# A change to a kernel

A Trainium2 kernel in raw Bass. Each change is traced through the code before it is run; then its result is given, and at the end why.

## The inputs

From the reference program:

~~~python
kernel_name = 'mk_conv_seq_d2_conv_nhwc256_r4_bc0e19'
~~~

The reference program's inputs, by name, type and shape:

~~~text
x: float32 [16, 56, 56, 64]
L0_conv_gamma: float32 [64]
L0_conv_beta: float32 [64]
L1_conv_n1_g: float32 [64]
L1_conv_n1_b: float32 [64]
L1_conv_n2_g: float32 [64]
L1_conv_n2_b: float32 [64]
L1_conv_w1: float32 [2, 8, 8, 8]
L1_conv_b1: float32 [2, 8, 8]
L1_conv_w2: float32 [2, 8, 8, 8]
L1_conv_b2: float32 [2, 8, 8]
L1_conv_mw1: float32 [64, 256]
L1_conv_mb1: float32 [256]
L1_conv_mw2: float32 [256, 64]
L1_conv_mb2: float32 [64]
~~~

## The kernel

This version passes the check below. Parts that the changes do not touch are left out, as marked.

~~~python
from contextlib import ExitStack
import numpy as np
import concourse.bass as bass
from concourse import mybir
F32 = mybir.dt.float32
F32R = mybir.dt.float32r
I32 = mybir.dt.int32
ALU = mybir.AluOpType
ACT = mybir.ActivationFunctionType
AX_X = mybir.AxisListType.X
B, H, W, C = 16, 56, 56, 64
N_TOK = B * H * W
# ... lines 13 to 80 left out
        return {"n2": BANK_X, "mlp": (BANK_M, 2)[what[1] % 2], "out": 1}[what[0]]
    return BANK_X if i == PAIRS - 2 and what == ("out", SLICES - 2) else BANK_M
class MlpChunks:
    def __init__(self, i):
        self.order = mlp_order(i)
        self.at = {what: k for k, what in enumerate(self.order)}
        self.bank = [mlp_bank(i, what) for what in self.order]
        self.before = before_in_bank(self.bank)
        self.act_done = {what: n + 1 for n, what in enumerate(what for what in self.order if what[0] != "out")}
CH_MLP = [MlpChunks(i) for i in range(PAIRS)]
C_CHUNKS = len(CH_MLP[0].order)
C_ACT, C_DVE = len(CH_MLP[0].act_done), SLICES
def out_done(s):
    return s + 1
CONST_COLS = {"ident": 128, "below": C, "minus": C, "f1": 2 * KR, "f2": 4 * KF, "invw": 112, "invh": 2 * ROWS,
              "mask1": 256, "mask2": 128}
PARAM_COLS = {"w1": 512, "w2": 256, "mw1": HID, "mw2": 2 * C, "beta": C, "g1": C, "b1": C, "mb2": 1,
              "fb2": 128, "gamma": 1, "g2": 1, "b2": 1, "fb1": 2, "mb1": 2, "g1c": 2, "b1c": 2}
def offsets(cols):
    at, out = 0, {}
    for name, n in cols.items():
        out[name] = (at, at + n)
        at += n
    return out, at
def build(nc, x, consts, params, out):
    c_at, c_n = offsets(CONST_COLS)
    p_at, p_n = offsets(PARAM_COLS)
    x_v = x.rearrange("(t b) h w c -> t (b h) (w c)", b=2)
    out_v = out.rearrange("(t b) h w c -> t (b h) (w c)", b=2)
    with ExitStack() as ctx:
        def sb(name, shape, dtype=F32):
            return ctx.enter_context(nc.sbuf_tensor(name, shape, dtype))
        def sem(name):
            return ctx.enter_context(nc.semaphore(name))
        cst = sb("cst", [128, c_n])
        prm = sb("prm", [128, p_n])
        def cc(name, rows=128):
            return cst[0:rows, c_at[name][0]:c_at[name][1]]
        def pp(name, rows=128):
            return prm[0:rows, p_at[name][0]:p_at[name][1]]
        ident = cc("ident")
        wy = sb("wy", [128, 128])
        w1s = sb("w1s", [128, 512])
        w2s = sb("w2s", [128, 256])
        mw1s = sb("mw1s", [128, HID])
        hbias = sb("hbias", [128, 2])
        b1_dc = sb("b1_dc", [128, 2])
        negm = sb("negm", [128, 1])
        CW = 130
        xin = sb("xin", [ROWS, FREE])
        ybuf = sb("ybuf", [ROWS, FREE])
        hbuf = sb("hbuf", [ROWS, WP * CW])
        rbuf = sb("rbuf", [ROWS, WP * CW])
        fbuf = sb("fbuf", [ROWS, FREE])
        n2 = sb("n2", [ROWS, FREE])
        xT = sb("xT", [128, WP * ROWS])
        u_r = sb("u_r", [128, CH * 2 * KR])
        p_y = sb("p_y", [128, CH * 128])
        o_g = sb("o_g", [128, 2 * KF * KR + C - KR])
        n2T = sb("n2T", [128, 2, 4 * ROWS])
        hid = sb("hid", [HH, 2, 2, 2, 4 * ROWS])
        mlp_t = sb("mlp_t", [128, 4 * ROWS])
        oslice = sb("oslice", [ROWS, 2, SW * C])
        layer2 = sb("layer2", [128, L2_BUFS, 512])
        clamped = sb("clamped", [128, L2_BUFS, 512])
        stats = sb("stats", [ROWS, W, 6])
        small = sb("small", [ROWS, 10, W])
        psum = ctx.enter_context(nc.psum_tensor("psum", [128, 8, 512], F32))
        s_ident, s_cst, s_prm, s_x = sem("s_ident"), sem("s_cst"), sem("s_prm"), [sem(f"s_x{j}") for j in range(4)]
        s_ones, s_pilot, s_pilot_sb = sem("s_ones"), sem("s_pilot"), sem("s_pilot_sb")
        s_cent, s_gram = sem("s_cent"), sem("s_gram")
# ... lines 152 to 158 stand in the diff
        row_ps = psum[0:1, 6, 64:64 + C]
        outer_ps = psum[0:C, 7, 256:256 + C]
        mcol_ps = psum[:, 7, 320:321]
        rowk_ps = [psum[0:C, 5 + j, 0:C + 1] for j in range(2)]
        wt_ps = psum[0:C, 7, 0:C]
        hb_ps = psum[:, BANK_M, 0:2]
        mwm_ps = psum[:, BANK_M, 128:128 + HID]
        pilot = sb("pilot", [128, C])
        pilot_w = sb("pilot_w", [ROWS, 128])
        gtmp = sb("gtmp", [C, C + 1])
        eps_i = sb("eps_i", [C, C])
        one_row = sb("one_row", [1, ROWS])
        beta_row = sb("beta_row", [1, C])
        elim = sb("elim", [C, 2, 2 * C])
        ahead_v = sb("ahead_v", [C, 2])
        pivot_inv = sb("pivot_inv", [C, 2])
        mult = sb("mult", [C, 2])
        rowd = sb("rowd", [1, 4 * C])
        scol = sb("scol", [C, 4])
        ediag = sb("ediag", [C, C])
        DV_IDENT = 3
        DV_GRAM = DV_IDENT + 3
# ... lines 181 to 187 stand in the diff
        xbuf = [xin, ybuf, fbuf, n2]
        cent = [hbuf, rbuf]
        x_in, pe_a, pe_b, pe_c = sem("x_in"), sem("pe_a"), sem("pe_b"), sem("pe_c")
        a_act, whitened = sem("a_act"), sem("whitened")
        b_act, b_dve = sem("b_act"), sem("b_dve")
        c_act, c_dve = sem("c_act"), sem("c_dve")
        ln_step = [sem("ln1_step"), sem("ln2_step")]
        norm1_step = sem("norm1_step")
        r_begun, h0_scaled, p_first, h_scaled = sem("r_begun"), sem("h0_scaled"), sem("p_first"), sem("h_scaled")
        shrunk, y_ready = sem("shrunk"), sem("y_ready")
        h_ready, r_ready = sem("h_ready"), sem("r_ready")
        n2_ready = sem("n2_ready")
        stored = [sem("stored0"), sem("stored1")]
        bank = [psum[:, j, :] for j in range(8)]
        u_v = u_r[0:ROWS, :].rearrange("p (m j) -> p m j", j=CH)
        g_v = u_r[:, 0:FREE].rearrange("p (m h w j) -> p m h w j", m=2, h=2, w=W)
        p_v = p_y[:, 0:2 * 2 * SPEC].rearrange("p (s h k w) -> p s h k w", s=2, h=2, k=KF)
        o_v = o_g[:, 0:2 * 2 * SPEC].rearrange("p (h k s w) -> p h s k w", h=2, s=2, k=KF)
        y_v = p_y[:].rearrange("p (c m) -> p c m", m=128)
        y_w = p_y[:].rearrange("p (h j m) -> p h j m", h=2, j=CH)[:, :, :, 0:KR].rearrange("p h j (b k) -> p h k b j", b=2)
        h_nat = hbuf[:, 0:FREE]
        rf = [rbuf[:, 0:FREE], fbuf[:]]
        h_w = h_nat.rearrange("p (j m) -> p j m", j=CH)
        h_tok = h_nat.rearrange("p (j w h) -> p w j h", j=CH, h=2)
        def quarter(q, cols):
            return slice(q * WP // 4 * cols, (q + 1) * WP // 4 * cols)
        def bc(ap2, n):
            return ap2.unsqueeze(2).broadcast_to((ROWS, n, C))
        def row(name, n):
            return pp(name, ROWS).unsqueeze(1).broadcast_to((ROWS, n, C))
        def half_h(k):
            return h_nat.rearrange("p (j w h) -> p j w h", j=CH, h=2)[:, :, k * WP:(k + 1) * WP, :]
        def row_h(name):
            return pp(name, ROWS).rearrange("p (j h) -> p j h", h=2).unsqueeze(2).broadcast_to((ROWS, CH, WP, 2))
        def layer_1_parts(k):
            part, half, b = k // 4, k // 2 % 2, k % 2
            a, z = L1_PARTS[part]
            t = bank[B_BANK[L1 + k]][:, 0:(z - a) * KF]
            return [(o_v[C * b:C * b + C, half, s, a:z, :], t[C * s:C * s + C, :].rearrange("p (k w) -> p k w", w=KF),
                     pp("fb1")[C * s:C * s + C, half:half + 1]) for s in range(2)]
        with nc.Block() as block:
            @block.sync
            def _(sp):
                def load_for_covariance():
                    for q in range(4):
                        sp.dma_start(xin[:, quarter(q, 2 * C)], x_v[0][:, quarter(q, 2 * C)]).then_inc(s_first[q], 16)
                    sp.dma_start(beta_row[:], params[0:1, p_at["beta"][0]:p_at["beta"][1]]).then_inc(s_beta, 16)
                    for t in range(1, PAIRS - 1):
                        if t >= 4:
                            sp.wait_ge(s_cent, t - 3)
                        sp.dma_start(xbuf[t % 4][:], x_v[t]).then_inc(s_x[t % 4], 16)
                        if t == 3:
                            sp.dma_start(cst[:, 0:c_at["f1"][0]], consts[:, 0:c_at["f1"][0]]).then_inc(s_ident, 16)
                    sp.wait_ge(s_cent, PAIRS - 4)
                    for q in range(4):
                        cols = quarter(q, 2 * C)
                        sp.dma_start(xbuf[3][:, cols], x_v[PAIRS - 1][:, cols]).then_inc(s_last[q], 16)
                    sp.wait_ge(s_gram, PAIRS)
                    sp.dma_start(prm[:], params).then_inc(s_prm, 16)
                    sp.dma_start(cst[:, c_at["f1"][0]:c_n], consts[:, c_at["f1"][0]:c_n]).then_inc(s_cst, 16)
                def load(p):
                    src = x_v[ORDER[p]]
                    sp.dma_start(xin[:], src).then_inc(x_in, 16)
                def store(p, s):
                    sp.wait_ge(c_dve, p * C_DVE + out_done(s))
                    o = out_v[ORDER[p]]
                    sp.dma_start(o[:, s * SW * C:(s + 1) * SW * C], oslice[:, s % 2, :]).then_inc(stored[s % 2], 16)
                load_for_covariance()
                sp.wait_ge(pe_a, 7)
                load(1)
                sp.wait_ge(pe_a, A_CHUNKS + 7)
                load(2)
                for i in range(1, PAIRS - 2):
                    sp.wait_ge(pe_a, (i + 1) * A_CHUNKS + 7)
                    load(i + 2)
                    for s in range(SLICES):
                        store(i - 1, s)
                for p in range(PAIRS - 3, PAIRS):
                    for s in range(SLICES):
                        store(p, s)
                sp.wait_ge(stored[0], 16 * 4 * PAIRS)
                sp.wait_ge(stored[1], 16 * 3 * PAIRS)
            @block.gpsimd
            def _(pool):
                nc.gpsimd.memset(pilot_w[:], 1.0 / ROWS).then_inc(s_ones, 1)
                for t in cent:
                    nc.gpsimd.memset(t[:].rearrange("p (w k) -> p w k", k=CW)[:, :, 0:CW:CW - 1], 1.0).then_inc(s_ones, 1)
                nc.gpsimd.memset(one_row[:], 1.0).then_inc(s_ones, 1)
                nc.gpsimd.memset(wy[:], 0.0).then_inc(s_ones, 1)
                nc.gpsimd.memset(o_g[:], 0.0).then_inc(s_ones, 1)
                nc.gpsimd.memset(p_y[:], 0.0).then_inc(s_ones, 1)
                nc.gpsimd.memset(u_r[:], 0.0).then_inc(s_ones, 1)
                y4 = ybuf[:].rearrange("p (w j h) -> p w j h", j=CH, h=2)
                r4 = [t.rearrange("p (w j h) -> p w j h", j=CH, h=2) for t in rf]
                def scale_and_bias(i):
                    h4 = h_nat.rearrange("p (j w h) -> p j w h", j=CH, h=2)
                    g, b = (pp(name, ROWS).rearrange("p (j h) -> p j h", h=2).unsqueeze(2).broadcast_to((ROWS, CH, W, 2))
                            for name in ("g1", "b1"))
                    pool.wait_ge(norm1_step, 4 * i + 4)
                    nc.gpsimd.tensor_tensor(h4, h4, g, ALU.mult).then_inc(h_scaled, 1)
                    pool.wait_ge(h_scaled, i)
                    nc.gpsimd.tensor_tensor(h4, h4, b, ALU.add).then_inc(h_ready, 1)
                def first_residual():
                    h4 = h_nat.rearrange("p (j w h) -> p j w h", j=CH, h=2)
                    y3, r3 = (t.rearrange("p (w c) -> p w c", c=C) for t in (ybuf[:], rf[0]))
                    pool.wait_ge(norm1_step, 4)
                    nc.gpsimd.tensor_tensor(r3, y3, row("b1", W), ALU.add).then_inc(r_begun, 1)
                    pool.wait_ge(pe_b, S2)
                    nc.gpsimd.tensor_tensor(h4, h4, pp("g1", ROWS).rearrange("p (j h) -> p j h", h=2).unsqueeze(2)
                                            .broadcast_to((ROWS, CH, W, 2)), ALU.mult).then_inc(h0_scaled, 1)
                    pool.wait_ge(r_begun, 1)
                    pool.wait_ge(h0_scaled, 1)
                    nc.gpsimd.tensor_tensor(r4[0], r4[0], h_tok, ALU.add).then_inc(r_ready, 1)
                def residual(i):
                    pool.wait_ge(h_ready, i)
                    for k in range(2):
                        ws = slice(k * WP, (k + 1) * WP)
                        if i > 1:
                            pool.wait_ge(c_dve, (i - 2) * C_DVE + out_done(3 + 3 * k))
                        nc.gpsimd.tensor_tensor(r4[i % 2][:, ws], h_tok[:, ws], y4[:, ws], ALU.add).then_inc(r_ready, 1)
                def shrunk_sum(i):
                    for c in range(8):
                        half, k = c // 4, c % 4
                        n = L2_KH[k] * C
                        pool.wait_ge(shrunk, i * 8 + c + 1)
# ... lines 313 to 318 stand in the diff
                scale_and_bias(1)
                residual(1)
                for i in range(1, PAIRS - 1):
                    shrunk_sum(i)
                    scale_and_bias(i + 1)
                    residual(i + 1)
                shrunk_sum(PAIRS - 1)
            @block.vector
            def _(dve):
                def rsqrt_newton(r, v, t, link):
                    link(nc.vector.tensor_scalar(r.bitcast(I32), v.bitcast(I32), -0.5, RSQRT_GUESS, ALU.mult, ALU.add))
                    for _ in range(3):
                        link(nc.vector.tensor_tensor(t, r, r, ALU.mult))
                        link(nc.vector.scalar_tensor_tensor(t, v, -0.5, t, ALU.mult, ALU.mult))
                        link(nc.vector.scalar_tensor_tensor(r, t, 1.5, r, ALU.add, ALU.mult))
                def covariance_and_factor():
                    count = [0]
                    def link(ins, wait=True):
                        ins.then_inc(s_dve, 1)
                        count[0] += 1
                        if wait:
                            dve.wait_ge(s_dve, count[0])
                    dve.wait_ge(s_pilot, 1)
                    nc.vector.tensor_copy(pilot[:], pil).then_inc(s_pilot_sb, 1)
                    dve.wait_ge(s_pilot_sb, 1)
                    dve.wait_ge(s_ones, 3)
                    def centred(t, cols_out, cols_in):
                        n = (cols_in.stop - cols_in.start) // (2 * C)
                        return nc.vector.tensor_tensor(
                            cent[t % 2][:, cols_out].rearrange("p (w k) -> p w k", k=CW)[:, :, 1:1 + 2 * C].rearrange("p w (t c) -> p w t c", t=2),
                            xbuf[t % 4][:, cols_in].rearrange("p (w t c) -> p w t c", t=2, c=C),
                            pilot[0:ROWS, :].unsqueeze(1).unsqueeze(1).broadcast_to((ROWS, n, 2, C)),
                            ALU.subtract)
                    def centre(t):
                        dve.wait_ge(s_x[t % 4], 16 * (t // 4) + (0 if t % 4 == 0 else 16))
                        if t >= 2:
                            dve.wait_ge(s_gram, t - 1)
                        centred(t, slice(0, WP * CW), slice(0, FREE)).then_inc(s_cent, 1)
                    for q in range(4):
                        if q > 0:
                            dve.wait_ge(s_first[q], 16)
                        centred(0, quarter(q, CW), quarter(q, 2 * C)).then_inc(s_cent_part if q < 3 else s_cent, 1)
                    for t in range(1, PAIRS - 1):
                        centre(t)
                    dve.wait_ge(s_ident, 16)
                    link(nc.vector.tensor_copy(elim[:, 0, C:2 * C], ident[0:C, 0:C]), wait=False)
                    link(nc.vector.tensor_copy(elim[:, 1, C:2 * C], ident[0:C, 0:C]), wait=False)
                    link(nc.vector.tensor_scalar(eps_i[:], ident[0:C, 0:C], EPS_COV, None, ALU.mult))
                    assert count[0] == DV_IDENT
                    dve.wait_ge(s_gram, PAIRS - 2)
                    for q in range(4):
                        dve.wait_ge(s_last[q], 16)
                        centred(PAIRS - 1, quarter(q, CW), quarter(q, 2 * C)).then_inc(s_cent_part if q < 3 else s_cent, 1)
                    dve.wait_ge(s_gram, PAIRS)
                    link(nc.vector.tensor_copy(gtmp[:], gram[C:2 * C, C + 1:CW]))
                    link(nc.vector.tensor_tensor(gtmp[:, C:C + 1], gram[0:C, 0:1], gtmp[:, C:C + 1], ALU.add), wait=False)
                    link(nc.vector.tensor_tensor(gtmp[:, 0:C], gram[0:C, 1:C + 1], gtmp[:, 0:C], ALU.add))
                    assert count[0] == DV_GRAM
                    dve.wait_ge(s_pe, 1)
                    link(nc.vector.tensor_scalar(rowd[:, 0:C], row_ps, 1.0 / N_TOK, None, ALU.mult))
                    assert count[0] == DV_ROW
                    link(nc.vector.scalar_tensor_tensor(
                        rowd[:, 2 * C:3 * C], pilot[0:1, :], -1.0, rowd[:, 0:C], ALU.mult, ALU.subtract))
                    link(nc.vector.tensor_copy(rowd[:, 3 * C:4 * C], rowd[:, 2 * C:3 * C]), wait=False)
                    assert count[0] == DV_NEG
                    dve.wait_ge(s_pe, 2)
                    link(nc.vector.scalar_tensor_tensor(
                        gtmp[:, 0:C], outer_ps, -float(N_TOK), gtmp[:, 0:C], ALU.mult, ALU.add))
                    link(nc.vector.scalar_tensor_tensor(
                        elim[:, 0, 0:C], gtmp[:, 0:C], (1.0 - EPS_COV) / (N_TOK - 1.0), eps_i[:], ALU.mult, ALU.add))
                    assert count[0] == DV_COV
                    for k in range(C - 1):
                        now, row_k = elim[:, k % 2, :], rowk_ps[k % 2]
                        dve.wait_ge(s_pe, 2 + k + 1)
                        inv = pivot_inv[:, k % 2:k % 2 + 1]
                        link(nc.vector.reciprocal(inv, row_k[:, 0:1]))
                        if k < C - 2:
# ... lines 396 to 404 stand in the diff
                    assert count[0] == DV_ELIM
                    dve.wait_ge(s_dve, DV_ELIM)
                    for j in range(2):
                        link(nc.vector.tensor_tensor(ediag[:, j::2], elim[:, j, j:C:2], ident[0:C, j:C:2], ALU.mult))
                    link(nc.vector.reduce_sum(scol[:, 1:2], ediag[:], AX_X))
                    assert count[0] == DV_DIAG
                    rsqrt_newton(scol[:, 2:3], scol[:, 1:2], scol[:, 0:1], link)
                    dve.wait_ge(s_prm, 16)
                    link(nc.vector.tensor_tensor(scol[:, 3:4], scol[:, 2:3], pp("gamma", C), ALU.mult))
                    link(nc.vector.tensor_scalar(ediag[:], elim[:, (C - 1) % 2, C:2 * C], scol[:, 3:4], None, ALU.mult))
                    assert count[0] == DV_W
                    dve.wait_ge(s_pe, 2 + C - 1 + 1)
                    dve.wait_ge(s_ones, MEMSETS)
                    for v in range(2):
                        link(nc.vector.tensor_copy(
                            wy[C * v:C * v + C, C * v:C * v + C].rearrange("p (j h) -> p h j", h=2),
                            wt_ps.rearrange("p (h j) -> p h j", h=2)))
                    assert count[0] == DV_WY
                def folded_weights():
                    dve.wait_ge(s_mlp_ps, 2)
                    nc.vector.tensor_tensor(hbias[:], hb_ps, pp("mb1"), ALU.add).then_inc(s_mlp, 1)
                    nc.vector.scalar_tensor_tensor(mw1s[:], mwm_ps, -float(ROWS) / C, mw1s[:], ALU.mult, ALU.add).then_inc(s_mlp, 1)
                def masked_weights():
                    dve.wait_ge(s_cst, 16)
                    for s in range(2):
                        for h in range(2):
                            cols = slice(256 * s + 128 * h, 256 * s + 128 * h + 128)
                            nc.vector.tensor_tensor(w1s[:, cols], pp("w1")[:, cols], cc("mask1")[:, 128 * s:128 * s + 128],
                                                    ALU.mult).then_inc(s_masked, 1)
                    for h in range(2):
                        nc.vector.tensor_tensor(w2s[:, 128 * h:128 * h + 128], pp("w2")[:, 128 * h:128 * h + 128], cc("mask2"),
                                                ALU.mult).then_inc(s_masked, 1)
                LN_LINKS = (17, 15)
                def stat_w(src, ws):
                    for w in ws:
                        last = nc.vector.bn_stats(stats[:, w, :], src[:, w * C:(w + 1) * C])
                    return last
                def mean_rstd(i, ln, half=None):
                    count = [1]
                    ws = slice(0, W) if half is None else slice(WP * half, WP * half + WP)
                    def link(ins):
                        ins.then_inc(ln_step[ln], 1)
                        count[0] += 1
                        return count[0]
                    def need(n):
                        dve.wait_ge(ln_step[ln], i * LN_LINKS[ln] + n + (LN_LINKS[ln] if half == 1 else 0))
                    need(1)
                    me, ve, mo, vo = (stats[:, ws, j] for j in (1, 2, 4, 5))
                    mean, dev, var, rstd, t = (small[:, 5 * ln + j, ws] for j in range(5))
                    a = link(nc.vector.tensor_tensor(dev, me, mo, ALU.subtract))
                    link(nc.vector.scalar_tensor_tensor(var, ve, C * EPS_LN, vo, ALU.add, ALU.add))
                    if ln == 0:
                        b = link(nc.vector.tensor_tensor(mean, me, mo, ALU.add))
                    need(a)
                    a = link(nc.vector.scalar_tensor_tensor(dev, dev, 0.25, dev, ALU.mult, ALU.mult))
                    if ln == 0:
                        need(b)
                        link(nc.vector.tensor_scalar(mean, mean, 0.5, None, ALU.mult))
                    need(a)
                    need(link(nc.vector.scalar_tensor_tensor(var, var, 1.0 / C, dev, ALU.mult, ALU.add)))
                    rsqrt_newton(rstd, var, t, lambda ins: need(link(ins)))
                    assert count[0] == LN_LINKS[ln]
                def norm_count(i, n):
                    return i * 4 + n
                def half_w(t, k):
                    return t[:, k * WP * C:(k + 1) * WP * C].rearrange("p (w c) -> p w c", c=C)
                def multiply_rstd(i, k):
                    nc.vector.tensor_tensor(half_w(n2, k), half_w(rf[i % 2], k), bc(small[:, 8, k * WP:(k + 1) * WP], WP),
                                            ALU.mult).then_inc(n2_ready, 1)
                def ln1_stats(i, parts):
                    dve.wait_ge(whitened, (i + 1) * 7)
# ... lines 476 to 486 left out
                def ln1_rstd(i, k):
                    dve.wait_ge(norm1_step, norm_count(i, 2 * k + 1))
                    nc.vector.tensor_tensor(half_h(k), half_h(k),
                                            small[:, 3, k * WP:(k + 1) * WP].unsqueeze(1).unsqueeze(3).broadcast_to((ROWS, CH, WP, 2)),
                                            ALU.mult).then_inc(norm1_step, 1)
# ... lines 492 to 497 left out
                def ev_whiten(i, ks):
# ... lines 499 to 502 left out
                    for k in ks:
                        dve.wait_ge(pe_a, i * A_CHUNKS + 7 + k + 1)
                        nc.vector.tensor_tensor(
                            ybuf[:, k * 512:(k + 1) * 512].rearrange("p (w c) -> p w c", c=C),
                            bank[WHITEN[k]][0:ROWS, :].rearrange("p (w c) -> p w c", c=C),
# ... lines 508 to 514 left out
                def ev_layer_2(i, cs):
                    for c in cs:
# ... lines 517 to 521 left out
                        nc.vector.tensor_tensor(
                            layer2[:, c % L2_BUFS, 0:n].rearrange("p (k m) -> p k m", m=C),
                            bank[B_BANK[L2 + c]][:, 0:n].rearrange("p (k m) -> p k m", m=C),
# ... lines 525 to 529 left out
                def ev_mlp(i, s):
# ... lines 531 to 535 left out
                    nc.vector.tensor_tensor(
                        oslice[:, s % 2, :].rearrange("p (w h j) -> p w h j", h=2, j=CH),
                        bank[CH_MLP[i].bank[k]][0:ROWS, :].rearrange("p (w h j) -> p w h j", h=2, j=CH),
                        rf[i % 2][:, s * SW * C:(s + 1) * SW * C].rearrange("p (w j h) -> p w h j", h=2, j=CH),
                        ALU.add).then_inc(c_dve, 1)
                def ev_inv_h(i, ks):
                    for k in ks:
# ... lines 543 to 547 left out
                        nc.vector.tensor_tensor(r, bank[B_BANK[FIN + k]][0:ROWS, 0:7 * C].rearrange("p (w j) -> p w j", w=WP),
# ... lines 549 to 606 left out
                def first_h():
                    for k in range(7):
                        dve.wait_ge(whitened, k + 1)
                        last = stat_w(ybuf, range(8 * k, 8 * k + 8))
                    last.then_inc(ln_step[0], 1)
                    mean_rstd(0, 0)
                    late, early = slice(Y0_DVE, W), slice(0, Y0_DVE)
                    nc.vector.scalar_tensor_tensor(small[:, 4, late], small[:, 0, late], -1.0, small[:, 3, late],
                                                   ALU.mult, ALU.mult).then_inc(h0_shift, 1)
                    y4 = ybuf[:].rearrange("p (w j h) -> p w j h", j=CH, h=2)
                    mean, rstd = (small[:, j, early].unsqueeze(2).unsqueeze(2).broadcast_to((ROWS, Y0_DVE, CH, 2)) for j in (0, 3))
                    nc.vector.tensor_tensor(h_tok[:, early], y4[:, early], mean, ALU.subtract).then_inc(h0_sub, 1)
                    dve.wait_ge(h0_sub, 1)
                    nc.vector.tensor_tensor(h_tok[:, early], h_tok[:, early], rstd, ALU.mult).then_inc(norm1_step, 2)
                    masked_weights()
                covariance_and_factor()
                first_h()
                step(0, True, False)
                for i in range(1, PAIRS - 1):
                    step(i, True, True)
                step(PAIRS - 1, False, True)
                last_mlp(PAIRS - 1)
            @block.tensor
            def _(pe):
                def covariance():
                    pe.wait_ge(s_ones, 1)
                    pe.wait_ge(s_first[0], 16)
                    nc.tensor.matmul(pil, pilot_w[:], xin[:, 0:C], start=True, stop=True).then_inc(s_pilot, 1)
                    def gram_tile(t):
                        for w in range(WP):
                            if t in (0, PAIRS - 1) and w % 7 == 0 and w < 21:
                                pe.wait_ge(s_cent_part, w // 7 + (1 if t == 0 else 4))
                            if w == (21 if t in (0, PAIRS - 1) else 0):
                                pe.wait_ge(s_cent, t + 1)
                            pair = cent[t % 2][:, w * CW:w * CW + CW]
                            if t < WIDE:
                                last = nc.tensor.matmul(gram, pair[:, 1:1 + 2 * C], pair, start=(t == 0 and w == 0), stop=False,
                                                        skip_group_check=True)
                                continue
                            for v in range(2):
                                cols = slice(v * (C + 1), (v + 1) * (C + 1))
                                last = nc.tensor.matmul(gram[C * v:C * v + C, cols], pair[:, 1 + C * v:1 + C * v + C], pair[:, cols],
                                                        start=False, stop=False, skip_group_check=True)
                        last.then_inc(s_gram, 1)
                    for t in range(PAIRS):
                        gram_tile(t)
                        if t == 0:
                            pe.wait_ge(s_beta, 16)
                            pe.wait_ge(s_ones, MEMSETS)
                            for k in range(5):
                                beta_rows(k)
                        if 4 <= t < PAIRS - 1:
                            transpose_x(0, ((0, 1, 2), (3, 4), (5, 6))[t - 4])
                    pe.wait_ge(s_ident, 16)
                    pe.wait_ge(a_act, 7)
                    pe.wait_ge(s_dve, DV_GRAM - 1)
                    nc.tensor.matmul(row_ps, gtmp[:, C:C + 1], ident[0:C, 0:C], start=True, stop=True).then_inc(s_pe, 1)
                    pe.wait_ge(s_dve, DV_ROW)
                    nc.tensor.matmul(outer_ps, rowd[:, 0:C], rowd[:, 0:C], start=True, stop=True).then_inc(s_pe, 1)
                def mean_column():
                    pe.wait_ge(s_dve, DV_COV)
                    nc.tensor.matmul(mcol_ps, rowd[:, 2 * C:4 * C], ident[0:1, 0:1], start=True, stop=True).then_inc(s_negm, 1)
                def beta_rows(k):
                    nc.tensor.matmul(bank[FIRST_WHITEN[k]][0:ROWS, :], one_row[:],
                                     beta_row[:].unsqueeze(1).broadcast_to((1, 8, C)), start=True, stop=False,
                                     skip_group_check=True)
                def folded_weights():
                    pe.wait_ge(s_mw1, 1)
                    pe.wait_ge(a_act, 2 * 7)
                    for m in range(2):
                        last = nc.tensor.matmul(hb_ps[:, m:m + 1], pp("mw1", C)[:, HH * m:HH * m + HH], pp("b2", C),
# ... lines 678 to 697 stand in the diff
                    pe.wait_ge(s_negm, 2)
                    pe.wait_ge(s_dve, DV_W)
                    nc.tensor.transpose(wt_ps, ediag[:], ident[0:C, 0:C]).then_inc(s_pe, 1)
                def free_b(i, k):
                    j, earlier = B_BEFORE[k]
                    if earlier:
                        if B_BANK[k] >= BANK_HID and i > 1:
                            pe.wait_ge(c_act, (i - 2) * C_ACT + CH_MLP[i - 2].act_done["hid", SLICES - 1, 1, 1])
                        if i == 0:
                            return bank[B_BANK[k]]
                        i = i - 1
                    if "act" in B_READERS[j]:
                        pe.wait_ge(b_act, i * B_ACT + b_done("act", j))
                    if "dve" in B_READERS[j]:
                        pe.wait_ge(b_dve, i * B_DVE + b_done("dve", j))
                    return bank[B_BANK[k]]
                def free_c(i, what):
                    mine = CH_MLP[i]
                    j, earlier = mine.before[mine.at[what]]
                    if not earlier:
                        if mine.order[j][0] == "out":
                            pe.wait_ge(c_dve, i * C_DVE + out_done(mine.order[j][1]))
                        else:
                            pe.wait_ge(c_act, i * C_ACT + mine.act_done[mine.order[j]])
                    elif what[0] == "hid" and last_pair(i):
                        pe.wait_ge(c_act, (i - 1) * C_ACT + CH_MLP[i - 1].act_done["hid", SLICES - 1, what[2], what[3]])
                    elif what[0] == "n2" and last_pair(i):
                        pe.wait_ge(c_dve, (i - 1) * C_DVE + out_done(SLICES - 2))
                    elif i > 0:
                        pe.wait_ge(c_act, i * C_ACT)
                        pe.wait_ge(c_dve, i * C_DVE)
                        if last_pair(i):
                            pe.wait_ge(b_dve, PAIRS * B_DVE)
                    return bank[mine.bank[mine.at[what]]]
                def transpose_x(i, ks):
                    if 0 in ks:
                        pe.wait_ge(*((x_in, 16 * i) if i > 0 else (s_x[0], 16)))
                    for k in ks:
                        if i == 0:
                            if k == 1:
                                pe.wait_ge(s_pilot_sb, 1)
                            if k > 1:
                                pe.wait_ge(a_act, k - 1)
                        elif i == 1:
                            pe.wait_ge(*((whitened, 1 + 3 * k) if k < 2 else (a_act, 7 + k - 1)))
                        elif k > 0:
                            pe.wait_ge(a_act, i * 7 + k)
                        elif i > 1:
                            pe.wait_ge(whitened, (i - 1) * 7 + 5)
                        t = bank[x_bank(i, k)]
                        for j in range(4):
                            w = 4 * k + j
                            last = nc.tensor.transpose(t[:, j * ROWS:(j + 1) * ROWS], xin[:, w * 128:w * 128 + 128],
                                                       ident[0:ROWS, 0:ROWS])
                        last.then_inc(pe_a, 1)
                def whiten(i, ks):
                    pe.wait_ge(*((a_act, i * 7 + 7) if i > 0 else (x0_ready, 1)))
                    for k in ks:
                        if i > 0 and 0 < k < 5:
                            pe.wait_ge(whitened, i * 7 + k)
                        t = bank[(WHITEN if i > 0 else FIRST_WHITEN)[k]]
                        for j in range(4):
                            w = 4 * k + j
                            last = nc.tensor.matmul(t[0:ROWS, j * 128:(j + 1) * 128], xT[:, w * ROWS:(w + 1) * ROWS],
                                                    wy[:], start=(i > 0), stop=True, skip_group_check=(i == 0))
                        last.then_inc(pe_a, 1)
                def dft_h(i):
                    if i == 0:
                        pe.wait_ge(norm1_step, 4)
                    else:
                        pe.wait_ge(h_ready, i)
                    for k in range(8):
# ... lines 770 to 774 left out
                        for j in range(4):
                            last = nc.tensor.matmul(t[0:ROWS, j * 2 * KR:(j + 1) * 2 * KR], h_w[:, 4 * k + j, :],
                                                    cc("f1", ROWS), start=True, stop=True)
                        last.then_inc(pe_b, 1)
                def dft_w(i):
                    pe.wait_ge(b_act, i * B_ACT + b_done("act", S2 - 1))
                    for k in range(8):
                        t = free_b(i, S2 + k)
                        for j in range(min(4, KF - 4 * k)):
                            last = nc.tensor.matmul(t[:, j * 4 * KF:(j + 1) * 4 * KF], u_r[0:ROWS, (4 * k + j) * 128:(4 * k + j + 1) * 128],
                                                    cc("f2", ROWS), start=True, stop=True)
                        last.then_inc(pe_b, 1)
                def layer_1(i):
                    if i == 0:
                        pe.wait_ge(s_masked, 6)
# ... lines 790 to 814 left out
                def inv_w(i, ks):
                    for k in ks:
                        pe.wait_ge(y_ready, i * 8 + 4 * (k // 4) + 4)
                        t = free_b(i, INVW + k)
                        for j in range(4):
                            last = nc.tensor.matmul(t[:, j * 112:j * 112 + 112], y_v[:, 4 * k + j, :], cc("invw"),
                                                    start=True, stop=True)
                        last.then_inc(pe_b, 1)
                def inv_h(i, k):
# ... lines 824 to 826 left out
                    for m in range(2):
                        g = g_v[:, m, h, q * WP:(q + 1) * WP, :].rearrange("p w j -> p (w j)")
                        for d in range(2):
                            rows = slice(C * d, C * d + KR)
                            one = nc.tensor.matmul(t[d][0:ROWS, 0:7 * C], cc("invh")[rows, ROWS * m:ROWS * m + ROWS], g[rows],
# ... lines 832 to 834 left out
                def transpose_n(i, s):
# ... lines 836 to 840 left out
                    for j in range(4):
                        w = 4 * s + j
                        last = nc.tensor.transpose(t[:, j * ROWS:(j + 1) * ROWS], n2[:, w * 128:w * 128 + 128],
                                                   ident[0:ROWS, 0:ROWS])
# ... lines 845 to 859 left out
                def turn_out(i, s):
                    t = free_c(i, ("out", s))
                    pe.wait_ge(c_act, i * C_ACT + CH_MLP[i].act_done["mlp", s])
                    for w in range(SW // 2):
                        last = nc.tensor.transpose(t[0:ROWS, w * 128:w * 128 + 128],
                                                   mlp_t[:, w * ROWS:(w + 1) * ROWS], ident)
# ... lines 866 to 953 left out
                pe.wait_ge(s_dve, DV_WY)
# ... lines 955 to 964 left out
            def _(act):
                def ev_x(i, ks):
                    for k in ks:
                        act.wait_ge(pe_a, i * A_CHUNKS + k + 1)
                        nc.scalar.activation(xT[:, k * 4 * ROWS:(k + 1) * 4 * ROWS], bank[x_bank(i, k)][:, 0:4 * ROWS],
                                             ACT.Identity, bias=negm[:]).then_inc(a_act, 1)
                def ev_dft_h(i):
                    for k in range(8):
# ... lines 973 to 975 left out
                        nc.scalar.copy(u_v[:, :, 4 * k:4 * k + 4],
                                       bank[B_BANK[S1 + k]][0:ROWS, 0:8 * KR].rearrange("p (j m) -> p m j", j=4)
                                       ).then_inc(b_act, 1)
                def scaled_dft_w(k, n):
                    t = bank[B_BANK[S2 + k]][:, 0:n * 4 * KF].rearrange("p (k s h w) -> p s h k w", s=2, h=2, w=KF)
# ... lines 981 to 991 left out
                def ev_dft_w(i):
                    for k in range(8):
# ... lines 994 to 998 left out
                        t = bank[B_BANK[S2 + k]][:, 0:n * 4 * KF].rearrange("p (k m w) -> p m k w", m=4, w=KF)
# ... lines 1000 to 1007 left out
                def ev_inv_w(i, ks):
                    for k in ks:
                        act.wait_ge(pe_b, i * B_CHUNKS + INVW + k + 1)
                        nc.scalar.copy(g_v[:, :, k // 4, :, 4 * (k % 4):4 * (k % 4) + 4],
                                       bank[B_BANK[INVW + k]][:, 0:448].rearrange("p (j w m) -> p m w j", j=4, m=2)).then_inc(b_act, 1)
                def ev_n2(i, s):
# ... lines 1014 to 1017 left out
                    nc.scalar.copy(n2T[:, s % 2, :], bank[CH_MLP[i].bank[k]][:, 0:4 * ROWS]).then_inc(c_act, 1)
                def gelu(i, s, m):
                    for v in range(2):
                        k = CH_MLP[i].at["hid", s, m, v]
                        act.wait_ge(pe_c, i * C_CHUNKS + k + 1)
                        nc.scalar.activation(hid[:, s % 2, m, v, :], bank[CH_MLP[i].bank[k]][:, 0:4 * ROWS], ACT.Gelu,
                                             bias=hbias[:, m:m + 1]).then_inc(c_act, 1)
                def ev_mlp_t(i, s):
# ... lines 1026 to 1029 left out
                    nc.scalar.activation(mlp_t[:], bank[CH_MLP[i].bank[k]][:, 0:4 * ROWS], ACT.Identity,
# ... lines 1031 to 1079 left out
                for k in range(7):
                    act.wait_ge(pe_a, k + 1)
                    nc.scalar.copy(xT[:, k * 4 * ROWS:(k + 1) * 4 * ROWS], bank[x_bank(0, k)][:, 0:4 * ROWS]).then_inc(a_act, 1)
                act.wait_ge(s_negm, 1)
                nc.scalar.copy(negm[:], mcol_ps).then_inc(s_negm, 1)
                act.wait_ge(s_negm, 2)
                act.wait_ge(a_act, 7)
                nc.scalar.activation(xT[:], xT[:], ACT.Identity, bias=negm[:]).then_inc(x0_ready, 1)
                act.wait_ge(s_prm, 16)
                nc.scalar.activation(mw1s[:], pp("mw1"), ACT.Identity, scale=pp("g2")).then_inc(s_mw1, 1)
                nc.scalar.activation(b1_dc[:], pp("b1c"), ACT.Identity, scale=float(W)).then_inc(s_b1, 1)
                act.wait_ge(s_ones, MEMSETS)
                act.wait_ge(s_b1, 1)
                for k in range(7):
                    act.wait_ge(pe_a, 7 + k + 1)
                    nc.scalar.copy(ybuf[:, k * 512:(k + 1) * 512], bank[FIRST_WHITEN[k]][0:ROWS, :]).then_inc(whitened, 1)
# ... lines 1096 to 1103 left out
                act.wait_ge(s_mlp, 2)
# ... lines 1105 to 1114 left out
def constants():
# ... lines 1116 to 1133 left out
    inv = np.zeros((2, 64, W, 2))
    for s, sign in enumerate((1.0, -1.0)):
        rows = slice(KF * s, KF * s + KF)
        inv[0, rows, :, 0] = (wk * cos).T
        inv[0, rows, :, 1] = sign * (wk * sin).T
        inv[1, rows, :, 0] = -(wk * sin).T
        inv[1, rows, :, 1] = sign * (wk * cos).T
    put("invw", inv.reshape(128, -1))
# ... lines 1142 to 1162 left out
    put("below", -np.tril(np.ones((C, C)), -1))
    put("minus", -np.eye(C))
    put("ident", np.eye(128))
# ... lines 1166 to 1225 left out
~~~

## The check

Each version is built for the chip and then run in the instruction-level simulator with its race detector on. The run must end, and the outputs must be finite and agree with the reference within bounds. A version can fail by a data race, a semaphore race, a deadlock, NaN or inf, wrong values, a read of memory that it has not written, or a refusal by the build. The simulator fills memory that was never written with NaN and refuses most reads of bytes that still belong to an earlier tile. The race detector takes semaphore waits and drains, with what follows from them, as order. Queue order serves between TensorE's matmuls and transposes, except in the row-tile case below; on another engine it does not order a compute instruction's write after an earlier compute instruction's read, whatever the distance. It also counts as data races, when nothing orders them, two engines on one PSUM bank and 32-partition quadrant, reads included; two matmuls from different row tiles of one tiling mode into one bank and quadrant; and two Pool instructions in which different Q7 cores both read or both write the same 16 partitions, the cores being counted from each operand's start partition. A wait on an engine's compute instruction covers its earlier compute instructions. Most reads of SBUF or PSUM bytes last written under another tensor's name are refused, padding included.

## Change 1, to the kernel above

~~~diff
--- before.py
+++ after.py
@@ -152,7 +152,7 @@
         s_first, s_cent_part = [sem(f"s_first{q}") for q in range(4)], sem("s_cent_part")
         s_last = [sem(f"s_last{q}") for q in range(4)]
         s_dve, s_pe = sem("s_dve"), sem("s_pe")
-        s_negm, s_mw1, s_b1, s_beta, x0_ready, s_mlp_ps, s_mlp, s_masked = (sem(n) for n in ("s_negm", "s_mw1", "s_b1", "s_beta", "x0_ready", "s_mlp_ps", "s_mlp", "s_masked"))
+        s_negm, s_mw1, s_b1, s_beta, x0_ready, s_mlp_ps, s_mlp, s_masked, s_mult = (sem(n) for n in ("s_negm", "s_mw1", "s_b1", "s_beta", "x0_ready", "s_mlp_ps", "s_mlp", "s_masked", "s_mult"))
         h0_shift, h0_sub = sem("h0_shift"), sem("h0_sub")
         gram = psum[:, 7, 0:CW]
         pil = psum[:, 6, 0:C]
@@ -181,7 +181,7 @@
         DV_ROW = DV_GRAM + 1
         DV_NEG = DV_ROW + 2
         DV_COV = DV_NEG + 2
-        DV_ELIM = DV_COV + 4 * (C - 1) - 1
+        DV_ELIM = DV_COV + 3 * (C - 1) - 1
         DV_DIAG = DV_ELIM + 3
         DV_W = DV_DIAG + 1 + 3 * 3 + 2
         DV_WY = DV_W + 2
@@ -313,6 +313,14 @@
                         yk = y_w[:, half, 8 * k:8 * k + L2_KH[k]]
                         a, b = (m[:, c % L2_BUFS, 0:n].rearrange("p (k b j) -> p k b j", b=2, j=CH) for m in (layer2, clamped))
                         nc.gpsimd.tensor_tensor(yk, a, b, ALU.subtract).then_inc(y_ready, 1)
+                def multipliers():
+                    pool.wait_ge(s_ident, 16)
+                    for k in range(C - 1):
+                        pool.wait_ge(s_dve, DV_COV + 3 * k + 1)
+                        nc.gpsimd.scalar_tensor_tensor(
+                            mult[:, k % 2:k % 2 + 1], elim[:, k % 2, k:k + 1], pivot_inv[:, k % 2:k % 2 + 1],
+                            cc("below", C)[:, k:k + 1], ALU.mult, ALU.mult).then_inc(s_mult, 1)
+                multipliers()
                 pool.wait_ge(s_prm, 16)
                 first_residual()
                 shrunk_sum(0)
@@ -396,9 +404,7 @@
                             link(nc.vector.scalar_tensor_tensor(
                                 ahead_v[:, k % 2:k % 2 + 1], row_k[:, 1:2], inv, cc("minus", C)[:, k:k + 1],
                                 ALU.mult, ALU.mult), wait=False)
-                        link(nc.vector.scalar_tensor_tensor(
-                            mult[:, k % 2:k % 2 + 1], now[:, k:k + 1], inv, cc("below", C)[:, k:k + 1],
-                            ALU.mult, ALU.mult))
+                        dve.wait_ge(s_mult, k + 1)
                         link(nc.vector.scalar_tensor_tensor(
                             elim[:, (k + 1) % 2, k + 1:k + 1 + C], row_k[:, 1:C + 1], mult[:, k % 2:k % 2 + 1],
                             now[:, k + 1:k + 1 + C], ALU.mult, ALU.add), wait=False)
@@ -678,20 +684,28 @@
                                                 start=True, stop=True)
                     last.then_inc(s_mlp_ps, 1)
                     nc.tensor.matmul(mwm_ps, pilot_w[0:C, :], mw1s[0:C, :], start=True, stop=True).then_inc(s_mlp_ps, 1)
+                def keep_clock(n):
+                    nc.tensor.matmul(bank[7][C:2 * C, 128:128 + n], ident[C:2 * C, C:2 * C], ident[C:2 * C, 0:n], start=True, stop=True)
                 def factor():
                     for k in range(C - 1):
                         j = max(k - 1, 0)
                         rows = elim[:, j % 2, k:k + C + 1]
-                        pe.wait_ge(s_dve, DV_COV + 4 * j)
+                        pe.wait_ge(s_dve, DV_COV + 3 * j)
                         one = nc.tensor.matmul(rowk_ps[k % 2], ident[0:C, k:k + 1].broadcast_to((C, C)), rows,
                                                start=True, stop=(k == 0))
+                        if k > 2:
+                            keep_clock(64)
                         if k > 0:
-                            pe.wait_ge(s_dve, DV_COV + 4 * j + 2)
+                            pe.wait_ge(s_dve, DV_COV + 3 * j + 2)
                             one = nc.tensor.matmul(rowk_ps[k % 2], ahead_v[:, j % 2:j % 2 + 1].broadcast_to((C, C)),
                                                    rows, start=False, stop=True)
                         one.then_inc(s_pe, 1)
                         if k == 0:
                             mean_column()
+                        if k == 2:
+                            pe.wait_ge(s_negm, 2)
+                        if k >= 2:
+                            keep_clock(128)
                     pe.wait_ge(s_dve, DV_ELIM)
                     for k in (5, 6):
                         beta_rows(k)
~~~

### Trace

1. The diff, hunk by hunk.
   - New semaphore `s_mult`: nine targets, nine names.
   - `DV_ELIM` uses `3 * (C - 1) - 1` in place of 4.
   - Pool gains `multipliers()`, called before `pool.wait_ge(s_prm, 16)`. It reads `elim`, `pivot_inv`, `below`, and writes `mult`.
   - VectorE loses the `mult` instruction and its wait, and gains `dve.wait_ge(s_mult, k + 1)`.
   - TensorE waits use 3 per trip. `keep_clock` writes bank 7, partitions 64:128, columns 128:128+n, and `s_negm` is awaited at k = 2.

2. Do the counts match? C is 64, so k runs 0 to 62. Each trip links the reciprocal, `ahead_v` (only if k < 62) and the `elim` update.
   - Trip 0 gives DV_COV+1, +2, +3.
   - Trip 30 gives +91, +92, +93.
   - Trip 62 gives +187, +188.
   - `DV_ELIM` is DV_COV + 189 - 1 = +188, so the assert holds, and the later constants build on it.

3. Do TensorE's waits name the right links? At k = 31, j = 30. `DV_COV + 3 * j` is +90, the update of trip 29, which wrote `elim[:, 0, ...]`, and j % 2 = 0. `DV_COV + 3 * j + 2` is +92, `ahead_v` of trip 30. At k = 1, the waits are +0 and +2: the covariance and the first `ahead_v`. At k = 62, j = 61 they are +183 and +185, both reached. Every count agrees.

4. Is the Pool instruction legal? All operands are [64, 1] float32 in SBUF at partition 0: `elim[:, k % 2, k:k + 1]`, the pointer scalar `pivot_inv`, and `cc("below", C)`. No PSUM operand is among them, which is what the Trainium skill's PSUM page forbids to GpSimd. The skill does not say whether this operation exists on Pool in particular. Nothing printed refuses it; some doubt stays.

5. Are the operands written before Pool reads them? `below` lies in `cst` before `f1`, loaded under `s_ident`, and Pool waits for 16. `pivot_inv` at trip k is link +3k+1, exactly the awaited value. Column k of `elim[:, k % 2]` is written by the update of trip k-1, which covers columns k to k+63 and is link +3k. The wait on +3k+1 covers that earlier VectorE instruction. For k = 0 the writer is `DV_COV`.

6. Can a buffer be rewritten too early?
   - `mult[:, 0]`: Pool writes it at k = 0 and again at k = 2, after +7. The VectorE reader is link +3, earlier than +7, so it is covered.
   - `pivot_inv[:, 0]`: rewritten by the reciprocal of trip 2, after VectorE passed `s_mult` 2, which covers Pool's trip-0 read.
   - `elim[:, 0]`: read by Pool at trip 0 and rewritten by the update of trip 1 after `s_mult` 2.
   - The update of trip 62 waits for `s_mult` 63, Pool's last.

7. What left with the removed link? Its wait covered `ahead_v` and the multiplier. The update now takes the multiplier from Pool's semaphore. It reads `now`, the update of trip k-1; the reciprocal's own `link` waits for +3k+1 and covers it. `ahead_v` is read only by TensorE, under its own wait. The update overwrites `elim[:, (k + 1) % 2]`, which TensorE read in its iteration k. VectorE has waited for `s_pe` 2+k+1, incremented by that iteration's last `rowk_ps` matmul. Each former duty has a carrier.

8. Could Pool's new position deadlock? `multipliers()` stands after all memsets, so `s_ones` is complete without it. `s_ident` depends on a load after t = 3, not on Pool. `s_dve` reaches DV_COV+1 without any Pool instruction after the memsets, and then the trips alternate. `s_prm` is loaded after `s_gram`, independent of any Pool instruction after the memsets. The memsets and consecutive multipliers touch different tensors or the same core range from partition 0. No cycle appears.

9. `keep_clock`: is it in bounds and initialised? n is 64 or 128, so columns end at 256. `ident[C:2 * C, ...]` is in `cst`, all 128 partitions, and `s_ident` was awaited before `factor`. Contraction is 64 rows at partition 64 and output starts at partition 64, both tile positions the skill's TensorE page allows.

10. Does `keep_clock` collide in bank 7, quadrants 2 and 3? `gram` columns 128 and 129 there overlap it, but VectorE's copy of `gram[C:2 * C, ...]` lies before `DV_GRAM`, and `factor` follows `DV_COV`. `mcol_ps` spans all partitions and ScalarE reads it. The first call is at k = 2, behind `pe.wait_ge(s_negm, 2)`, which that copy increments; the `k > 2` calls follow. ScalarE needs only `s_negm` 1 from `mean_column()` at k = 0, after evictions TensorE already awaited, so no hang arises. `outer_ps` and `wt_ps` use quadrants 0 and 1.

11. Does the call between the two `rowk_ps` matmuls spoil their sum? Those sit in bank 5 or 6, partitions 0:64. The skill's PSUM page says a first matmul clears bits only in its own bank and written quadrants, here bank 7, quadrants 2 and 3. The partial row stays intact.

12. Could the last `keep_clock` meet a matmul of another row tile? `beta_rows(5)` and `(6)` follow at once, with one row at partition 0. Their banks `FIRST_WHITEN` are in left-out lines. In printed lines `wt_ps` starts a group in bank 7 afterwards, which would clear bits of a beta group kept there; that argues against bank 7. Anything after `DV_WY` follows the `wt_ps` transpose's `s_pe`, which covers all `keep_clock` calls.

13. Weighing. The arithmetic order of the multiplier is unchanged, so values stay. The riskiest new access is Pool's read of `elim` beside VectorE's ping-pong rewriting; `pool.wait_ge(s_dve, DV_COV + 3 * k + 1)` and `dve.wait_ge(s_mult, k + 1)` close it both ways. What remains is the Pool operation's acceptance by the build and the unseen bank list. The forecast is a pass.

Verdict before the run: it passes the check (chance of passing: 86 in 100).

### Result

The version was refused by the build.

~~~text
ValueError: I-215: Engine Pool is invalid for TensorScalarPtr instruction. Must be DVE. A scalar_tensor_tensor runs only on the Vector engine (DVE), and the compiler refuses the program. Use nc.vector.scalar_tensor_tensor
  line 1237, in kernel: build(nc, aps["x_dram"], aps["consts_dram"], aps["params_dram"], out)
  line 270, in build: @block.gpsimd
  line 323, in _: multipliers()
  line 320, in multipliers: nc.gpsimd.scalar_tensor_tensor(
~~~

## Trying a fix

The build's message names the engine and the operation: a `scalar_tensor_tensor`, encoded as TensorScalarPtr, runs only on VectorE. Its innermost line, 320, is the call in `multipliers()` that the change added to Pool; it replaced the VectorE instruction. Step 4 left exactly this doubt open. The repair must form elim times pivot_inv times below on Pool by an accepted operation. Pool already runs `tensor_tensor` with `ALU.mult`, and all three operands are [64, 1], so two such products serve, the first held in `mult`. The second reads the first's output, so Pool needs a wait between them. Both increment `s_mult`: trip k gives 2k+1 and 2k+2, and VectorE must wait for 2k+2. No other printed Pool call is a `scalar_tensor_tensor`.

~~~diff
--- before.py
+++ after.py
@@ -318,7 +318,8 @@
                     for k in range(C - 1):
                         pool.wait_ge(s_dve, DV_COV + 3 * k + 1)
-                        nc.gpsimd.scalar_tensor_tensor(
-                            mult[:, k % 2:k % 2 + 1], elim[:, k % 2, k:k + 1], pivot_inv[:, k % 2:k % 2 + 1],
-                            cc("below", C)[:, k:k + 1], ALU.mult, ALU.mult).then_inc(s_mult, 1)
+                        m = mult[:, k % 2:k % 2 + 1]
+                        nc.gpsimd.tensor_tensor(m, elim[:, k % 2, k:k + 1], pivot_inv[:, k % 2:k % 2 + 1], ALU.mult).then_inc(s_mult, 1)
+                        pool.wait_ge(s_mult, 2 * k + 1)
+                        nc.gpsimd.tensor_tensor(m, m, cc("below", C)[:, k:k + 1], ALU.mult).then_inc(s_mult, 1)
                 multipliers()
                 pool.wait_ge(s_prm, 16)
@@ -405,5 +406,5 @@
                                 ahead_v[:, k % 2:k % 2 + 1], row_k[:, 1:2], inv, cc("minus", C)[:, k:k + 1],
                                 ALU.mult, ALU.mult), wait=False)
-                        dve.wait_ge(s_mult, k + 1)
+                        dve.wait_ge(s_mult, 2 * k + 2)
                         link(nc.vector.scalar_tensor_tensor(
                             elim[:, (k + 1) % 2, k + 1:k + 1 + C], row_k[:, 1:C + 1], mult[:, k % 2:k % 2 + 1],
~~~

Both products use an operation Pool already runs, in the same multiplication order. VectorE's wait for 2k+2 covers both, ending at 126 in trip 62. The next trip's increment follows Pool's wait on `s_dve`, hence the reader of `mult` two trips back. `s_dve` counts do not move. The refusal came before simulation, so a fault in `keep_clock` or the left-out banks could still show; the traced order makes that unlikely. Chance of passing: 88 in 100.

The patched version passed the check.

The run confirms that the build accepts `tensor_tensor` on Pool and that the check passes with waits on 2k+1 and 2k+2; the patched version was not run on a chip. The patch cures the fault and adds no more order than the two products need. It gives up the single fused instruction: each trip now has two Pool instructions with a wait between them. The multiplier stays on Pool, and no other printed place needs mending.

## Why change 1 failed

An operation is tied to the engines that can run it, apart from its operands and memories: a `scalar_tensor_tensor` belongs on VectorE. The rule comes from the build's message. Before the change the same multiplier, with the same operands, was issued through `nc.vector`, which protected it. The refusal came before any simulation, so ordering, counts and values were first examined in the run of the patched version.

On a chip. The build refuses this version, so no program exists and nothing reaches a chip.

The trace in hindsight. Step 4 went wrong. It looked at the shapes, the start partition and the absence of PSUM, then wrote "Nothing printed refuses it; some doubt stays." Legality was thus assumed from the operands, while the question was about the operation and the engine together. Step 13 named the build's acceptance as a remaining risk yet still forecast a pass.

The printed code gave a hint. In the kernel before the change every printed `scalar_tensor_tensor` stands on `nc.vector`, while the arithmetic printed on `nc.gpsimd` is `tensor_tensor` only. That is no proof, but the new call was the first of its kind printed on that queue. The patched version uses the operation that the printed Pool code already vouched for.

Step 6 holds on a recount: `mult[:, 0]` at k = 2 is rewritten after link +7, and its VectorE reader is link +3. The counts in steps 2 and 3 also hold. In the patched version the `s_mult` values of step 6 double, while the `s_dve` counts stay.

To carry over. When a change moves an instruction to another engine, check that the operation itself is accepted on that engine, not only its operands and memories; here `scalar_tensor_tensor` was refused on Pool, while two `tensor_tensor` products with a semaphore wait between them were accepted.
